# A change to a kernel

A Trainium2 kernel in raw Bass. Each change is traced through the code before it is run; then its result is given, and at the end why.

## The inputs

From the reference program:

~~~python
kernel_name = 'mk_pixart_resid_d1_seqx_r8_b65e8d'
~~~

The reference program's inputs, by name, type and shape:

~~~text
x: float32 [4, 512, 128]
ctx_1024: float32 [4, 77, 128]
condB_tau: float32 [4]
fside_BxS2_0: float32 [4, 77]
L0_xcond_Wq: float32 [128, 128]
L0_xcond_bq: float32 [128]
L0_xcond_Wk: float32 [128, 128]
L0_xcond_bk: float32 [128]
L0_xcond_Wv: float32 [128, 128]
L0_xcond_bv: float32 [128]
L0_xcond_Wo: float32 [128, 128]
L0_xcond_bo: float32 [128]
L0_ffn_expert_sel: float32 [64, 128]
L0_ffn_keys: float32 [64, 128, 128]
L0_ffn_values: float32 [64, 128, 128]
~~~

## The kernel

This version passes the check below. Parts that the changes do not touch are left out, as marked.

~~~python
from contextlib import ExitStack
import concourse.bass as bass
from concourse import mybir
F32 = mybir.dt.float32
BF16 = mybir.dt.bfloat16
F32R = mybir.dt.float32r
I32 = mybir.dt.int32
U32 = mybir.dt.uint32
ALU = mybir.AluOpType
ACT = mybir.ActivationFunctionType
AX = mybir.AxisListType
P = 128
B, L, D = 4, 512, 128
S = 77
H, E = 16, 8
# ... lines 16 to 25 stand in the diff
GROUPS = 2
BG = B // GROUPS
TG = T * BG
CAP = TG * TOPK + NE
CH = 4
# ... lines 31 to 35 left out
def block_kernel(nc, x, ctx_in, tau, fside, Wq, bq, Wk, bk, Wv, bv, Wo, bo, esel, keys, values, out, xs, ys):
    xf = x.rearrange("b l d -> (b l) d")
    of = out.rearrange("b l d -> (b l) d")
    with ExitStack() as stack:
        def sb(name, shape, dt=F32):
            return stack.enter_context(nc.sbuf_tensor(name, shape, dt))
        def sem(name):
            return stack.enter_context(nc.semaphore(name))
        x_sb = sb("x_sb", [P, NT, D])
        x1_sb = x_sb
# ... lines 46 to 75 stand in the diff
        jcol = sb("jcol", [P, 1])
        gbase = sb("gbase", [P, 1])
        zeros64 = sb("zeros64", [P, NE])
# ... lines 79 to 82 left out
        ve1 = sb("ve1", [P, T])
# ... lines 84 to 96 stand in the diff
        ve2 = sb("ve2", [P, T])
        rs2 = sb("rs2", [P, T])
        xn2T = sb("xn2T", [P, L])
# ... lines 100 to 105 left out
        gates = sb("gates", [P, NT * TOPK])
        OH = sb("OH", [P, TG, TOPK, NE])
        ctxT = OH[:].rearrange("p t k e -> p (t k e)")[:, 0:B * RP].rearrange("p (b r) -> p b r", b=B)
        mask = sb("mask", [P, TG, NE], BF16)
        cnt_i = sb("cnt_i", [P, NE], I32)
        cnt_t = sb("cnt_t", [P, NE], I32)
        ntile = sb("ntile", [P, NE])
# ... lines 113 to 119 stand in the diff
        ej = sb("ej", [P, 1])
# ... lines 121 to 128 stand in the diff
        o += B * D
        sel_nat = pt1[0:NE, o:o + D]
        o += D
# ... lines 132 to 143 stand in the diff
        psM = stack.enter_context(nc.psum_tensor("psM", [P, 512], F32))
        mTp = psO[:, 0:256].bitcast(BF16)
        x0_in, x_in, w_in, k_in, v_in = sem("x0_in"), sem("x_in"), sem("w_in"), sem("k_in"), sem("v_in")
# ... lines 147 to 151 left out
        kb_zeroed = sem("kb_zeroed")
        negm_zeroed = sem("negm_zeroed")
        ident_set = sem("ident_set")
        identb_set = sem("identb_set")
        tri_set = sem("tri_set")
        small_set = sem("small_set")
        vm0_set = sem("vm0_set")
        vmask_set = sem("vmask_set")
# ... lines 160 to 166 left out
        wT_sb = sem("wT_sb")
        ctxT_ps = sem("ctxT_ps")
# ... lines 169 to 175 stand in the diff
        dh_set = sem("dh_set")
# ... lines 177 to 184 left out
        vt_sb = sem("vt_sb")
        vb_set = sem("vb_set")
        den_set = sem("den_set")
# ... lines 188 to 192 left out
        xnT_ps = sem("xnT_ps")
# ... lines 194 to 201 stand in the diff
        ve_done = sem("ve_done")
# ... lines 203 to 207 left out
        mT_ps = sem("mT_ps")
# ... lines 209 to 218 stand in the diff
        ln2_aggr = sem("ln2_aggr")
# ... lines 220 to 224 left out
        ex_done = sem("ex_done")
# ... lines 226 to 257 left out
        xg_in = [sem(f"xg_in{k}") for k in range(UN)]
# ... lines 259 to 265 stand in the diff
        def load_rows(sp, m, k):
            sp.dma_start(xg[k], xs[bass.ds(at(m) * (CH * P), CH * P), :].rearrange("(a p) d -> p a d", p=P)
                         ).then_inc(xg_in[k], 16)
        def store_rows(sp, m, k):
            sp.wait_ge(g_y_sb, at(m, 1))
            sp.dma_start(ys[bass.ds(at(m) * (CH * P), CH * P), :].rearrange("(a p) d -> p a d", p=P),
                         yb[k].rearrange("p (a d) -> p a d", a=CH)).then_inc(y_out[k], 16)
        @block.sync
        def _(sp):
            xv = xf.rearrange("(t p) d -> p t d", p=P)
            sp.dma_start(x_sb[:, 0:T], xv[:, 0:T]).then_inc(x0_in, 16)
# ... lines 277 to 282 left out
            half = GROUPS * CAP * P // GROUPS // zr
# ... lines 284 to 291 left out
            for g in range(GROUPS):
# ... lines 293 to 305 left out
                with sp.Fori(lo // UN, hi // UN) as r:
                    for k in range(UN):
                        sp.wait_ge(g_xT_ps, r * UN + (k + 1))
                        load_rows(sp, (r * UN, k + UN), k)
                        store_rows(sp, (r * UN, k), k % 2)
            for k in range(UN):
                store_rows(sp, (0, NCH - UN + k), k % 2)
            with sp.Fori(0, NT // 2) as r:
# ... lines 314 to 320 stand in the diff
        def _(pool):
            g = nc.gpsimd
            g.memset(onesf[:], 1.0).then_inc(ones_set, 1)
            g.memset(onev[:], 1.0).then_inc(ones_set, 1)
            g.memset(onesb[:], 1.0).then_inc(ones_set, 1)
            g.iota(pidx[:], pattern=[[0, 1]], base=0, channel_multiplier=1).then_inc(iota_set, 1)
# ... lines 327 to 334 left out
            g.affine_select(out=ident[:], in_=onesf[:], pattern=[[-1, P]], compare_op=ALU.is_equal, fill=0.0,
                            base=0, channel_multiplier=1).then_inc(ident_set, 1)
# ... lines 337 to 349 stand in the diff
            g.affine_select(out=tri[:], in_=onesb[:], pattern=[[1, P]], compare_op=ALU.is_gt, fill=0.0,
# ... lines 351 to 371 stand in the diff
                g.tensor_tensor(rs[:], ve[:], mhalf[:], ALU.pow).then_inc(done, 1)
            def add_bo(n):
                pool.wait_ge(xn1_ready, n + 1)
                pool.wait_ge(w_in, 16 * NSMALL)
# ... lines 376 to 379 left out
            def scatter(count):
                for _ in range(min(count, len(scatters))):
                    j = scatters.pop(0)
                    g.indirect_dma_start(out=xs[:, :], out_offset=bass.IndirectOffsetOnAxis(ap=slots[:, j:j + 1], axis=0),
# ... lines 384 to 394 stand in the diff
            spread_keys(0, 0)
            add_bo(0)
            rstd(1, ve1, rs1, ve_done, ln1_rstd)
# ... lines 398 to 409 stand in the diff
                    rstd(n - 1, ve2, rs2, ve2_done, ln2_rstd)
                if n + 2 < B:
                    add_bo(n + 2)
                if n >= BG + 1 and (n - 1) % BG == 0:
                    i = (n - 1) // BG - 1
                    pool.wait_ge(slots_done, i + 1)
                    pool.wait_ge(xn2_done, BG * (i + 1))
# ... lines 417 to 419 left out
            for j in range(NT * TOPK):
# ... lines 421 to 424 left out
                if j >= TG * TOPK:
                    pool.wait_ge(acc_done, j - TG * TOPK + 1)
                g.indirect_dma_start(out=gb[:, j % (TG * TOPK), :], out_offset=None, in_=ys[0:(grp + 1) * CAP * P, :],
                                     in_offset=bass.IndirectOffsetOnAxis(ap=slots[:, j:j + 1], axis=0)
                                     ).then_inc(gb_in[j // TOPK % TG], 16)
        @block.scalar
        def _(act):
# ... lines 432 to 475 stand in the diff
            def exp_logits(n, k):
# ... lines 477 to 479 left out
                a.activation(ex[:].rearrange("p t e -> p (t e)"), psM[:, 0:T * NE], ACT.Exp,
                             scale=-1.0).then_inc(ex_done, 1)
# ... lines 482 to 489 stand in the diff
                if more:
                    copy_xnT(n + 1)
                if n < B:
                    copy_shifts(n, k)
# ... lines 494 to 512 stand in the diff
            def copy_ghT(m, k):
                act.wait_ge(g_hT_ps, at(m, 1))
                a.copy(hT[k], psB[k][:]).then_inc(g_hT_sb, 1)
# ... lines 516 to 524 left out
        def _(dve):
# ... lines 526 to 532 left out
            dve.wait_ge(pint_set, 4)
# ... lines 534 to 539 stand in the diff
            v.tensor_scalar(hmask[0:3 * HR], hrow[0:3 * HR], pflt[0:3 * HR, 0:1], None, ALU.is_equal).then_inc(hmask_set, 1)
            dve.wait_ge(isd_set, 1)
            v.tensor_scalar(hmask[3 * HR:P], hrow[3 * HR:P], pflt[3 * HR:P, 2:3], isd[3 * HR:P, 0:1], ALU.is_equal,
# ... lines 543 to 564 left out
            def norm1(n):
                dve.wait_ge(x_in if n else x0_in, 16)
                ln_stats(n, x_tile, st1, ln1_stats)
                ln_aggr(n, st1, mv1, ve1, ln1_stats, ln1_aggr, ve_done)
# ... lines 569 to 581 stand in the diff
                    v.tensor_copy(qs[k][3 * HR:P, gi, :], mTp[gi * HR:(gi + 1) * HR, :]).then_inc(mT_dve, 1)
# ... lines 583 to 589 left out
            def split_max(n, k):
# ... lines 591 to 594 left out
                v.tensor_scalar(negm[:, :, 0:HG], m, -1.0, None, ALU.mult).then_inc(split_hi, 1)
# ... lines 596 to 610 stand in the diff
                v.tensor_tensor(x1_sb[:, bass.ds(n * T, T), :], psM[:].rearrange("p (t d) -> p t d", t=T),
                                x_sb[:, bass.ds(n * T, T), :],
                                ALU.add).then_inc(x1_done, 1)
# ... lines 614 to 618 left out
            def choose(n):
                dve.wait_ge(ex_done, n + 1)
                v.tensor_scalar(wv[:], ex[:], -1.0, -1.0, ALU.mult, ALU.add).then_inc(w_done, 1)
# ... lines 622 to 633 left out
                t0 = n % BG * T
# ... lines 635 to 642 left out
                v.tensor_scalar(gates[:, bass.ds(n * (T * TOPK), T * TOPK)], rgate[:].rearrange("p t k -> p (t k)"),
                                -1.0, None, ALU.mult).then_inc(gates_done, 1)
            def route(i):
                dve.wait_ge(route_ps, i + 1)
                v.tensor_scalar(cnt_i[:], psA[:, 1, 0:NE], float(P - 1), None, ALU.add).then_inc(cnt_done, 1)
# ... lines 648 to 652 left out
                v.tensor_tensor_scan(incl[:], ntile[:], zeros64[:], gbase[:, 0:1], ALU.add, ALU.add).then_inc(incl_done, 1)
                dve.wait_ge(incl_done, i + 1)
                v.tensor_tensor(excl[:], incl[:], ntile[:], ALU.subtract).then_inc(excl_done, 1)
# ... lines 656 to 666 stand in the diff
                dve.wait_ge(slotf_done, i + 1)
                v.tensor_copy(slots[:, bass.ds(i * (TG * TOPK), TG * TOPK)], slotf[:]).then_inc(slots_done, 1)
# ... lines 669 to 671 left out
                v.tensor_scalar(jcol[:], jcol[:], float(CAP), None, ALU.add).then_inc(step_done, 1)
                v.tensor_scalar(gbase[:], gbase[:], float(CAP), None, ALU.add).then_inc(step_done, 1)
# ... lines 674 to 697 left out
            v.tensor_scalar(d3[lastb], dl[lastb], rm[lastb, 1:2], rm[lastb, 2:3], ALU.mult, ALU.add).then_inc(d3_set, 1)
# ... lines 699 to 705 left out
            k3 = K3[lows].rearrange("p g b s -> p g (b s)")
            dve.wait_ge(kTf_set, NG)
# ... lines 708 to 718 stand in the diff
            maxima(0, 0, 0, 2 * T)
            split_max(0, 0)
            for n in range(B + 2):
                k = n % 2
                more = n + 1 < B
# ... lines 724 to 730 stand in the diff
                    route((n - 1) // BG - 1)
                    tile_experts((n - 1) // BG - 1)
                if more:
                    maxima(n + 1, 1 - k, 0, T)
                if 1 <= n <= B:
# ... lines 736 to 748 stand in the diff
                dve.wait_ge(g_h_ps, at(m, 1))
                v.tensor_scalar(hr[k], psA[:, 2 + k, :], 0.0, None, ALU.max).then_inc(g_h_sb, 1)
            def copy_out(m, k, stored):
# ... lines 752 to 754 left out
                v.tensor_copy(yb[k], (psO, psM)[k][:]).then_inc(g_y_sb, 1)
# ... lines 756 to 767 left out
            for i in range(GROUPS):
                for t in range(TG):
                    dve.wait_ge(gb_in[t], (i + 1) * (16 * TOPK))
                    if i or t >= 2:
                        dve.wait_ge(o_out[t % 2], i * (16 * TG // 2) + 16 * (t // 2))
                    for c in range(TOPK):
# ... lines 774 to 781 stand in the diff
            t_ = nc.tensor
            pe.wait_ge(w_in, 16 * NSMALL)
            pe.wait_ge(ident_set, 1)
# ... lines 785 to 790 left out
            t_.transpose(psO[:, 0:NE], sel_nat, ident[0:NE, 0:NE]).then_inc(selT_ps, 1)
            pe.wait_ge(wkS_set, 1)
            pe.wait_ge(ctxT_sb, 1)
            for gi in range(NG):
                t_.matmul(psA[0:3 * HR, gi, 0:B * S].rearrange("p (b s) -> p b s", b=B),
# ... lines 796 to 803 stand in the diff
                for t in range(T):
                    ins = t_.transpose(dst[:, t * P:(t + 1) * P], src[:, t, :], ident[:])
                ins.then_inc(done, 1)
            def turn_xn1(n):
                pe.wait_ge(xn1_ready, n + 1)
# ... lines 809 to 826 stand in the diff
                    ins = t_.matmul(psA[:, gi, 0:R], qs[k][:, gi, t * P:(t + 1) * P], Ks[k][:, gi, 0:R],
                                    start=True, stop=True)
                ins.then_inc(a_ps, 1)
            def shift_rows(n):
                pe.wait_ge(split_lo, n + 1)
                for t in range(T):
                    ins = t_.transpose(mTp[:, t * P:(t + 1) * P],
                                       negm[:, t * NG:(t + 1) * NG, :].rearrange("p g j -> p (g j)"), identb[:])
# ... lines 835 to 872 stand in the diff
                pe.wait_ge(x1_done, n + 1)
                transposes(xn2_sb[:, n * T:(n + 1) * T], psM, xn2T_ps)
# ... lines 875 to 879 left out
            def count(i):
                pe.wait_ge(mask_done, BG * (i + 1))
# ... lines 882 to 889 left out
            def turn_table(i):
                pe.wait_ge(ej_done, i + 1)
                t_.matmul(psA[0:1, 2, 0:CAP], ej[0:CAP, 0:1], ident[0:CAP, 0:CAP], start=True, stop=True
# ... lines 893 to 905 stand in the diff
            pe.wait_ge(identb_set, 1)
# ... lines 907 to 912 stand in the diff
                if more:
# ... lines 914 to 956 stand in the diff
                _, vals = nc.values_load_multi_w_load_instructions(
                    etab[0:1, bass.ds(at(m) * CH, chunks * CH)], engines=(mybir.EngineType.PE,), min_val=0, max_val=NE - 1,
# ... lines 959 to 998 left out
            def step(m, arrived, es_before, es_now):
                base, off = m
# ... lines 1001 to 1037 left out
~~~

## The check

Each version is built for the chip and then run in the instruction-level simulator with its race detector on. The run must end, and the outputs must be finite and agree with the reference within bounds. A version can fail by a data race, a semaphore race, a deadlock, NaN or inf, wrong values, a read of memory that it has not written, or a refusal by the build. The simulator fills memory that was never written with NaN and refuses most reads of bytes that still belong to an earlier tile. The race detector takes semaphore waits and drains, with what follows from them, as order. Queue order serves between TensorE's matmuls and transposes, except in the row-tile case below; on another engine it does not order a compute instruction's write after an earlier compute instruction's read, whatever the distance. It also counts as data races, when nothing orders them, two engines on one PSUM bank and 32-partition quadrant, reads included; two matmuls from different row tiles of one tiling mode into one bank and quadrant; and two Pool instructions in which different Q7 cores both read or both write the same 16 partitions, the cores being counted from each operand's start partition. A wait on an engine's compute instruction covers its earlier compute instructions. Most reads of SBUF or PSUM bytes last written under another tensor's name are refused, padding included.

## Change 1, to the kernel above

~~~diff
--- before.py
+++ after.py
@@ -16,10 +16,10 @@
 HG = 4
 NG = H // HG
 R = HG * S
-NC = (R + P - 1) // P
-RP = NC * P
+TR = R - 2 * P
+RP = 2 * P + P // 2
+NU = NG * 2 + NG // 2
 HR = HG * E
-VW = HG * E + HG
 T = L // P
 NT = B * T
 NE, TOPK = 64, 4
@@ -46,30 +46,33 @@
         xn2_sb = sb("xn2_sb", [P, NT, D])
         keys_sb = sb("keys_sb", [P, NE, P])
         vals_sb = sb("vals_sb", [P, NE, D])
-        wT = sb("wT", [P, 2, D])
+        wT = sb("wT", [P, 4, D])
         selT = sb("selT", [P, NE])
-        bqS = sb("bqS", [3 * HR, NG])
+        bq_col = sb("bq_col", [P, 1])
         bkS = sb("bkS", [3 * HR, NG])
         bv_bc = sb("bv_bc", [P, D])
         bo_bc = sb("bo_bc", [P, D])
         tau_bc = sb("tau_bc", [P, B])
-        wqS = sb("wqS", [P, NG, 3, HR])
-        wkS = sb("wkS", [P, NG, 3, HR])
         K3 = sb("K3", [P, NG, B, S], F32R)
-        Vb = sb("Vb", [P, B, NC, NG, VW])
+        vt = sb("vt", [P, B, 3, D])
+        Vb = sb("Vb", [P, NU, 4, HR])
         ident = sb("ident", [P, P])
         identb = sb("identb", [P, P], BF16)
         onesf = sb("onesf", [P, P])
         onesb = sb("onesb", [P, P], BF16)
         tri = sb("tri", [P, P], BF16)
-        onev = sb("onev", [P, NC, HG])
-        vm0 = sb("vm0", [P, NC, HG])
-        vmask = sb("vmask", [P, NC, HG])
+        onev = sb("onev", [P, 3, HG])
+        vm0 = sb("vm0", [P, 3, HG])
+        vm1 = sb("vm1", [P, HG])
+        vm2 = sb("vm2", [P, HG])
+        vmask = sb("vmask", [P, 4, HG])
+        selq = sb("selq", [P, NG, 6, HR], F32R)
         pidx = sb("pidx", [P, 1], I32)
         pint = sb("pint", [P, 5], I32)
         pflt = sb("pflt", [P, 5])
         hrow = sb("hrow", [P, HG])
         hmask = sb("hmask", [P, HG])
+        isd0 = sb("isd0", [P, 1])
         isd = sb("isd", [P, 1])
         rm = sb("rm", [P, 3])
         iota_e = sb("iota_e", [P, NE])
@@ -84,13 +87,16 @@
         rs1 = sb("rs1", [P, T])
         xn1 = sb("xn1", [P, T, D])
         xnT = sb("xnT", [P, L])
+        qf = xnT
+        qh = sb("qh", [P, L], F32R)
+        ql = sb("ql", [P, L], F32R)
         qs = [sb(f"qs{k}", [P, NG, L], F32R) for k in range(BG)]
-        Ks = [sb(f"Ks{k}", [P, NG, RP], F32R) for k in range(BG)]
+        Ks = [sb(f"Ks{k}", [P, NG, R], F32R) for k in range(BG)]
+        KsT = [sb(f"KsT{k}", [P, NG, P], F32R) for k in range(BG)]
         mx = [sb(f"mx{k}", [P, T, H]) for k in range(BG)]
         negm = sb("negm", [P, T * NG, HR], BF16)
-        PT = [sb(f"PT{k}", [P, NG * NC, L]) for k in range(BG)]
-        rden = sb("rden", [P, 2 * NG, HG])
-        att = sb("att", [P, T, D])
+        PT = [sb(f"PT{k}", [P, NU, L]) for k in range(BG)]
+        rden = sb("rden", [2 * HR, L])
         aT = sb("aT", [P, L])
         st2 = sb("st2", [P, T, 6])
         mv2 = sb("mv2", [P, T, 2])
@@ -113,7 +119,7 @@
         incl = sb("incl", [P, NE])
         excl = sb("excl", [P, NE])
         sbase = sb("sbase", [P, NE])
-        pos = sb("pos", [P, TG, NE])
+        pos = xnT[:].rearrange("p (t e) -> p t e", e=NE)
         slotf = sb("slotf", [P, TG * TOPK])
         slots = sb("slots", [P, NT * TOPK], I32)
         lecmp = sb("lecmp", [P, NE])
@@ -121,8 +127,7 @@
         etab = sb("etab", [1, GROUPS * CAP], I32)
         pt0 = PT[0][:].rearrange("p v l -> p (v l)")
         pt1 = PT[1][:].rearrange("p v l -> p (v l)")
-        vt = pt1[:, 0:B * NC * D].rearrange("p (b c d) -> p b c d", b=B, c=NC)
-        o = B * NC * D
+        o = 0
         w_nat = pt1[:, o:o + 4 * D].rearrange("p (j d) -> p j d", d=D)
         o += 4 * D
         ctx_nat = pt1[0:S, o:o + B * D].rearrange("p (b d) -> p b d", b=B)
@@ -132,12 +137,13 @@
         KTf = pt1[:, o:o + NG * B * S].rearrange("p (g r) -> p g r", g=NG)
         o += NG * B * S
         tau_rep, delta_bc, dl, d3 = [pt1[:, o + j * B * S:o + (j + 1) * B * S] for j in range(4)]
+        wkS = pt1[:, o + 5 * B * S:o + 5 * B * S + NG * 3 * HR].rearrange("p (g r c) -> p g r c", g=NG, r=3)
         dh = pt1[:, o + 4 * B * S:o + 5 * B * S].bitcast(F32R)
         gb = pt0[:, 0:TG * TOPK * D].rearrange("p (j d) -> p j d", d=D)
-        room = [pt1[:, j * CH * P:(j + 1) * CH * P] for j in range(NG * NC)]
+        room = [pt1[:, j * CH * P:(j + 1) * CH * P] for j in range(NU)] + [pt0[:, j * CH * P:(j + 1) * CH * P] for j in range(NU - 2, NU)]
         xg = [room[k].rearrange("p (a d) -> p a d", a=CH) for k in range(UN)]
         xT, hr, hT, yb = room[4:6], room[6:8], room[8:10], room[10:12]
-        ot = [sb(f"ot{k}", [P, D]) for k in range(2)]
+        ot = [xn1[:, k, :] for k in range(2)]
         psA = stack.enter_context(nc.psum_tensor("psA", [P, NG, 512], F32))
         psB = [stack.enter_context(nc.psum_tensor(f"psB{k}", [P, 512], F32)) for k in range(2)]
         psO = stack.enter_context(nc.psum_tensor("psO", [P, 512], F32))
@@ -169,7 +175,6 @@
         ctxT_sb = sem("ctxT_sb")
         selT_ps = sem("selT_ps")
         selT_sb = sem("selT_sb")
-        wqS_set = sem("wqS_set")
         wkS_set = sem("wkS_set")
         isd_set = sem("isd_set")
         tau_set = sem("tau_set")
@@ -194,8 +199,17 @@
         xnT_sb = sem("xnT_sb")
         q_ps = sem("q_ps")
         qh_sb = sem("qh_sb")
+        qf_sb = sem("qf_sb")
+        stack_ps = sem("stack_ps")
+        stack_sb = sem("stack_sb")
+        rden_done = sem("rden_done")
+        isd0_set = sem("isd0_set")
+        selq_zeroed = sem("selq_zeroed")
+        selq_set = sem("selq_set")
+        vb_zeroed = sem("vb_zeroed")
+        vm1_set = sem("vm1_set")
+        vm2_set = sem("vm2_set")
         ql_sb = sem("ql_sb")
-        rows_reset = sem("rows_reset")
         kb_ready = sem("kb_ready")
         mT_act = sem("mT_act")
         mT_dve = sem("mT_dve")
@@ -209,10 +223,7 @@
         b_ps = sem("b_ps")
         exp_done = sem("exp_done")
         o_ps = sem("o_ps")
-        rden_done = sem("rden_done")
         att_done = sem("att_done")
-        aT_ps = sem("aT_ps")
-        aT_sb = sem("aT_sb")
         y_ps = sem("y_ps")
         x1_done = sem("x1_done")
         ln2_stats = sem("ln2_stats")
@@ -259,7 +270,7 @@
         y_out = [sem(f"y_out{k}") for k in range(2)]
         gb_in = [sem(f"gb_in{k}") for k in range(TG)]
         o_out = [sem(f"o_out{k}") for k in range(2)]
-        NSMALL = 16
+        NSMALL = 14
         def at(m, d=0):
             return m[0] + (m[1] + d)
         block = stack.enter_context(nc.Block())
@@ -314,7 +325,7 @@
                 t0 = r * 2
                 for k in range(2):
                     sp.wait_ge(acc_done, t0 * TOPK + (k + 1) * TOPK)
-                    sp.dma_start(of[bass.ds((t0 + k) * P, P), :], ot[k][:]).then_inc(o_out[k], 16)
+                    sp.dma_start(of[bass.ds((t0 + k) * P, P), :], ot[k]).then_inc(o_out[k], 16)
             for k in range(2):
                 sp.wait_ge(o_out[k], 16 * NT // 2)
         @block.gpsimd
@@ -337,13 +348,28 @@
             g.memset(ctxT[:, :, R:RP], 0.0).then_inc(ctxT_zeroed, 1)
             g.affine_select(out=identb[:], in_=onesb[:], pattern=[[-1, P]], compare_op=ALU.is_equal, fill=0.0,
                             base=0, channel_multiplier=1).then_inc(identb_set, 1)
-            g.affine_select(out=vm0[:], in_=onev[:], pattern=[[P, NC], [-S, HG]], compare_op=ALU.is_ge, fill=0.0,
+            g.affine_select(out=vm0[:], in_=onev[:], pattern=[[P, 3], [-S, HG]], compare_op=ALU.is_ge, fill=0.0,
                             base=0, channel_multiplier=1).then_inc(vm0_set, 1)
+            g.affine_select(out=vm1[:], in_=onev[:, 0, :], pattern=[[-S, HG]], compare_op=ALU.is_ge, fill=0.0,
+                            base=P + P // 2, channel_multiplier=1).then_inc(vm1_set, 1)
             pool.wait_ge(vm0_set, 1)
-            g.affine_select(out=vmask[:], in_=vm0[:], pattern=[[-P, NC], [S, HG]], compare_op=ALU.is_ge, fill=0.0,
+            g.affine_select(out=vmask[:, 0:3], in_=vm0[:], pattern=[[-P, 3], [S, HG]], compare_op=ALU.is_ge, fill=0.0,
                             base=S - 1, channel_multiplier=-1).then_inc(vmask_set, 1)
+            pool.wait_ge(vm1_set, 1)
+            g.affine_select(out=vm2[:], in_=vm1[:], pattern=[[S, HG]], compare_op=ALU.is_ge, fill=0.0,
+                            base=S - 1 - P - P // 2, channel_multiplier=-1).then_inc(vm2_set, 1)
+            pool.wait_ge(vm2_set, 1)
+            g.affine_select(out=vmask[:, 3], in_=vm2[:], pattern=[[0, HG]], compare_op=ALU.is_ge, fill=0.0,
+                            base=-(P // 2), channel_multiplier=1).then_inc(vmask_set, 1)
+            g.memset(selq[:].bitcast(F32), 0.0).then_inc(selq_zeroed, 1)
+            g.memset(Vb[:], 0.0).then_inc(vb_zeroed, 1)
+            pool.wait_ge(ident_set, 1)
+            pool.wait_ge(selq_zeroed, 1)
+            eye = ident[:].rearrange("p (g c) -> p g () c", g=NG)
+            g.tensor_copy(selq[:, :, 0:2, :], eye.broadcast_to([P, NG, 2, HR])).then_inc(selq_set, 1)
+            g.tensor_copy(selq[:, :, 4:5, :], eye).then_inc(selq_set, 1)
             for k in range(BG):
-                g.memset(Ks[k][:, :, R:RP].bitcast(F32), 0.0).then_inc(kb_zeroed, 1)
+                g.memset(KsT[k][:].bitcast(F32), 0.0).then_inc(kb_zeroed, 1)
             g.memset(negm[:], 0.0).then_inc(negm_zeroed, 1)
             pool.wait_ge(negm_zeroed, 1)
             g.memset(negm[:, :, 2 * HG:2 * HG + 2], 1.0).then_inc(negm_zeroed, 1)
@@ -351,21 +377,32 @@
                             base=0, channel_multiplier=-1).then_inc(tri_set, 1)
             g.memset(zeros64[:], 0.0).then_inc(small_set, 1)
             g.memset(gbase[:], 0.0).then_inc(small_set, 1)
-            pool.wait_ge(vmask_set, 1)
-            for c in range(NC):
-                g.tensor_copy(Vb[:, :, c, :, HG * E:VW],
-                              vmask[:, c:c + 1, :].rearrange("p a h -> p a () h").broadcast_to([P, B, NG, HG])
-                              ).then_inc(den_set, 1)
+            pool.wait_ge(vmask_set, 2)
+            pool.wait_ge(vb_zeroed, 1)
+            for p in range(NG // 2):
+                for a in range(2):
+                    v0, tail = 5 * p + 2 * a, 5 * p + 4
+                    g.tensor_copy(Vb[:, v0:v0 + 2, 2 + a, :].rearrange("p c (h e) -> p c h e", h=HG),
+                                  vmask[:, 0:2, :].rearrange("p c h -> p c h ()").broadcast_to([P, 2, HG, E])
+                                  ).then_inc(den_set, 1)
+                    g.tensor_copy(Vb[:, tail:tail + 1, 2 + a, :].rearrange("p c (h e) -> p c h e", h=HG),
+                                  vmask[:, 2 + a:3 + a, :].rearrange("p c h -> p c h ()").broadcast_to([P, 1, HG, E])
+                                  ).then_inc(den_set, 1)
             def spread_keys(n, k):
                 pool.wait_ge(k3_set, 1)
                 pool.wait_ge(delta_set, 1)
                 pool.wait_ge(hmask_set, 2)
                 if n >= BG:
-                    pool.wait_ge(b_ps, NG * NC * (n - BG + 1))
+                    pool.wait_ge(b_ps, NU * (n - BG + 1))
                 for gi in range(NG):
-                    ins = g.tensor_tensor(Ks[k][:, gi, 0:R].rearrange("p (h s) -> p h s", h=HG),
-                                          K3[:, gi, n:n + 1, :].bitcast(F32).broadcast_to([P, HG, S]),
-                                          hmask[:].rearrange("p h -> p h ()").broadcast_to([P, HG, S]), ALU.mult)
+                    g.tensor_tensor(Ks[k][:, gi, 0:R].rearrange("p (h s) -> p h s", h=HG),
+                                    K3[:, gi, n:n + 1, :].bitcast(F32).broadcast_to([P, HG, S]),
+                                    hmask[:].rearrange("p h -> p h ()").broadcast_to([P, HG, S]), ALU.mult)
+                for a in range(2):
+                    ins = g.tensor_tensor(KsT[k][:].rearrange("p (b a) c -> p a b c", a=2)[:, a, :, 64 * a:64 * a + TR],
+                                          K3[:].rearrange("p (b a) n s -> p a b n s", a=2)[:, a, :, n, S - TR:S].bitcast(F32),
+                                          hmask[:, HG - 1:HG].rearrange("p h -> p h ()").broadcast_to([P, NG // 2, TR]),
+                                          ALU.mult)
                 ins.then_inc(kb_ready, 1)
             def rstd(n, ve, rs, eps, done):
                 pool.wait_ge(eps, n + 1)
@@ -384,11 +421,20 @@
                                          in_=xn2_sb[:, j // TOPK, :], in_offset=None).then_inc(scattered[j // (TG * TOPK)], 16)
             def spread_values(b):
                 pool.wait_ge(vt_sb, b + 1)
-                for c in range(NC):
-                    ins = g.tensor_tensor(Vb[:, b, c, :, 0:HG * E].rearrange("p g (h e) -> p g h e", h=HG),
-                                          vt[:, b, c, :].rearrange("p (g h e) -> p g h e", g=NG, h=HG),
-                                          vmask[:, c:c + 1, :].rearrange("p a h -> p a h ()").broadcast_to([P, NG, HG, E]),
-                                          ALU.mult)
+                if b:
+                    pool.wait_ge(o_ps, 2 * b)
+                for p in range(NG // 2):
+                    for a in range(2):
+                        cols = slice((2 * p + a) * HR, (2 * p + a + 1) * HR)
+                        v0, tail = 5 * p + 2 * a, 5 * p + 4
+                        g.tensor_tensor(Vb[:, v0:v0 + 2, a, :].rearrange("p c (h e) -> p c h e", h=HG),
+                                        vt[:, b, 0:2, cols].rearrange("p c (h e) -> p c h e", h=HG),
+                                        vmask[:, 0:2, :].rearrange("p c h -> p c h ()").broadcast_to([P, 2, HG, E]),
+                                        ALU.mult)
+                        ins = g.tensor_tensor(Vb[:, tail:tail + 1, a, :].rearrange("p c (h e) -> p c h e", h=HG),
+                                              vt[:, b, 2:3, cols].rearrange("p c (h e) -> p c h e", h=HG),
+                                              vmask[:, 2 + a:3 + a, :].rearrange("p c h -> p c h ()"
+                                                                                 ).broadcast_to([P, 1, HG, E]), ALU.mult)
                 ins.then_inc(vb_set, 1)
             pool.wait_ge(small_set, 1)
             rstd(0, ve1, rs1, ve_done, ln1_rstd)
@@ -398,12 +444,12 @@
             spread_values(0)
             spread_keys(1, 1)
             add_bo(1)
-            for b in range(1, B):
-                spread_values(b)
             for n in range(B + 2):
                 if BG <= n + 1 < B:
                     spread_keys(n + 1, (n + 1) % 2)
                 scatter(12)
+                if 2 <= n <= B:
+                    spread_values(n - 1)
                 if n + 2 < B:
                     rstd(n + 2, ve1, rs1, ve_done, ln1_rstd)
                 if 1 <= n <= B:
@@ -432,44 +478,42 @@
             a = nc.scalar
             with nc.allow_non_contiguous_dma(reason="bias columns and broadcast rows, small"):
                 act.dma_start(sel_nat, esel).then_inc(w_in, 16)
+                act.dma_start(bq_col[:], bq.rearrange("(p a) -> p a", a=1)).then_inc(w_in, 16)
                 for r in range(3):
-                    rows = slice(r * HR, (r + 1) * HR)
-                    act.dma_start(bqS[rows, :], bq.rearrange("(g p) -> p g", p=HR)).then_inc(w_in, 16)
-                    act.dma_start(bkS[rows, :], bk.rearrange("(g p) -> p g", p=HR)).then_inc(w_in, 16)
+                    act.dma_start(bkS[r * HR:(r + 1) * HR, :], bk.rearrange("(g p) -> p g", p=HR)).then_inc(w_in, 16)
                 act.dma_start(bv_bc[:], bv.rearrange("(a d) -> a d", a=1).broadcast_to([P, D])).then_inc(w_in, 16)
                 act.dma_start(bo_bc[:], bo.rearrange("(a d) -> a d", a=1).broadcast_to([P, D])).then_inc(w_in, 16)
                 act.dma_start(tau_bc[:], tau.rearrange("(a d) -> a d", a=1).broadcast_to([P, B])).then_inc(w_in, 16)
                 act.dma_start(delta_bc.rearrange("p (b s) -> p b s", b=B),
                               fside.rearrange("(a b) s -> a b s", a=1).broadcast_to([P, B, S])).then_inc(w_in, 16)
             act.wait_ge(wT_ps, 1)
-            a.copy(wkS[:], psB[0][:, D:2 * D].rearrange("p (g c) -> p g () c", g=NG).broadcast_to([P, NG, 3, HR])
+            a.copy(wkS, psB[0][:, D:2 * D].rearrange("p (g c) -> p g () c", g=NG).broadcast_to([P, NG, 3, HR])
                    ).then_inc(wkS_set, 1)
-            a.copy(wqS[:], psB[0][:, 0:D].rearrange("p (g c) -> p g () c", g=NG).broadcast_to([P, NG, 3, HR])
-                   ).then_inc(wqS_set, 1)
-            a.copy(wT[:].rearrange("p j d -> p (j d)"), psB[0][:, 2 * D:4 * D]).then_inc(wT_sb, 1)
+            a.copy(wT[:].rearrange("p j d -> p (j d)"), psB[0][:]).then_inc(wT_sb, 1)
             def copy_xnT(n):
                 act.wait_ge(xnT_ps, n + 1)
+                if n:
+                    act.wait_ge(ql_sb, n)
                 a.copy(xnT[:], psA[:, NG - 1, :]).then_inc(xnT_sb, 1)
-            def reset_rows(k):
-                act.wait_ge(isd_set, 1)
-                a.copy(qs[k][3 * HR:P].rearrange("p g l -> p (g l)"),
-                       isd[3 * HR:P, 0:1].broadcast_to([HR, NG * L])).then_inc(rows_reset, 1)
-            def high_q(n, k):
+            def copy_q(n):
+                act.wait_ge(q_ps, n + 1)
+                if n:
+                    act.wait_ge(stack_ps, NG * n)
+                a.activation(qh[:], psA[:, 2, :], ACT.Identity, bias=bq_col[:, 0:1]).then_inc(qh_sb, 1)
+                a.activation(qf[:], psA[:, 2, :], ACT.Identity, bias=bq_col[:, 0:1]).then_inc(qf_sb, 1)
+            def copy_stack(n, k):
+                act.wait_ge(isd0_set, 2)
                 for gi in range(NG):
-                    act.wait_ge(q_ps, NG * n + gi + 1)
-                    a.activation(qs[k][0:3 * HR, gi, :], psA[0:3 * HR, gi, :], ACT.Identity,
-                                 bias=bqS[:, gi:gi + 1]).then_inc(qh_sb, 1)
+                    act.wait_ge(stack_ps, NG * n + gi + 1)
+                    a.activation(qs[k][:, gi, :], psA[:, gi, :], ACT.Identity, bias=isd0[:, 0:1]).then_inc(stack_sb, 1)
             def copy_shifts(n, k):
                 act.wait_ge(mT_ps, n + 1)
                 for gi in range(2):
                     a.copy(qs[k][3 * HR:P, gi, :], mTp[gi * HR:(gi + 1) * HR, :]).then_inc(mT_act, 1)
             def exps(n, k, v0, v1):
                 for v in range(v0, v1):
-                    act.wait_ge(b_ps, NG * NC * n + v + 1)
+                    act.wait_ge(b_ps, NU * n + v + 1)
                     a.activation(PT[k][:, v, :], psB[v % 2][:], ACT.Exp, scale=SCALE).then_inc(exp_done, 1)
-            def copy_aT(n, k):
-                act.wait_ge(aT_ps, n + 1)
-                a.copy(aT[:], psM[:]).then_inc(aT_sb, 1)
             def copy_xn2T(n, k):
                 act.wait_ge(xn2T_ps, n + 1)
                 a.copy(xn2T[:], psM[:]).then_inc(xn2T_sb, 1)
@@ -482,8 +526,8 @@
             act.wait_ge(kTf_set, NG)
             a.copy(K3[0:3 * HR].rearrange("p g b s -> p g (b s)"), KTf[0:3 * HR]).then_inc(k3h_set, 1)
             copy_xnT(0)
-            high_q(0, 0)
-            reset_rows(0)
+            copy_q(0)
+            copy_stack(0, 0)
             for n in range(B + 2):
                 k = n % 2
                 more = n + 1 < B
@@ -494,19 +538,15 @@
                 if n >= 2:
                     copy_xn2T(n - 2, 0)
                 if more:
-                    high_q(n + 1, 1 - k)
+                    copy_q(n + 1)
                 if n >= 2:
                     exp_logits(n - 2, 0)
                 if n < B:
-                    exps(n, k, 0, 1)
+                    exps(n, k, 0, 3)
                 if more:
-                    if n:
-                        act.wait_ge(b_ps, NG * NC * n)
-                    reset_rows(1 - k)
+                    copy_stack(n + 1, 1 - k)
                 if n < B:
-                    exps(n, k, 1, NG * NC)
-                if 1 <= n <= B:
-                    copy_aT(n - 1, 0)
+                    exps(n, k, 3, NU)
             def copy_gxT(m, k):
                 act.wait_ge(g_xT_ps, at(m, 1))
                 a.copy(xT[k], psA[:, k, :]).then_inc(g_xT_sb, 1)
@@ -534,6 +574,8 @@
             v.tensor_copy(pflt[:, 0:4], pint[:, 0:4]).then_inc(pflt_set, 1)
             dve.wait_ge(pflt_set, 1)
             v.tensor_scalar(isd[:], pflt[:, 3:4], float(HG), None, ALU.is_equal).then_inc(isd_set, 1)
+            v.memset(isd0[0:3 * HR], 0.0).then_inc(isd0_set, 1)
+            v.tensor_scalar(isd0[3 * HR:P], pflt[3 * HR:P, 3:4], float(HG), None, ALU.is_equal).then_inc(isd0_set, 1)
             v.tensor_scalar(rm[:, 0:1], pflt[:, 1:2], float(2 * HG), None, ALU.is_equal).then_inc(rm_set, 1)
             v.tensor_scalar(rm[:, 1:2], pflt[:, 1:2], float(2 * HG + 1), None, ALU.is_equal).then_inc(rm_set, 1)
             v.tensor_scalar(rm[:, 2:3], pflt[:, 0:1], 0.0, None, ALU.is_equal).then_inc(rm_set, 1)
@@ -569,13 +611,12 @@
                 if n:
                     dve.wait_ge(xnT_ps, n)
                 ln_apply(n, x_tile, xn1, mv1, rs1, ln1_aggr, ln1_rstd, xn1_ready)
-            def low_q(n, k):
-                rows = slice(2 * HR, 3 * HR)
-                for gi in range(NG):
-                    dve.wait_ge(qh_sb, NG * n + gi + 1)
-                    v.scalar_tensor_tensor(out=qs[k][rows, gi, :], in0=psA[rows, gi, :], scalar=bqS[rows, gi:gi + 1],
-                                           in1=qs[k][rows, gi, :].bitcast(F32), op0=ALU.add, op1=ALU.subtract
-                                           ).then_inc(ql_sb, 1)
+            def low_q(n):
+                dve.wait_ge(qh_sb, n + 1)
+                dve.wait_ge(qf_sb, n + 1)
+                if n:
+                    dve.wait_ge(stack_ps, NG * n)
+                v.tensor_tensor(ql[:], qf[:], qh[:].bitcast(F32), ALU.subtract).then_inc(ql_sb, 1)
             def copy_shifts(n, k):
                 dve.wait_ge(mT_ps, n + 1)
                 for gi in range(2, NG):
@@ -596,15 +637,13 @@
                 dve.wait_ge(split_hi, n + 1)
                 v.scalar_tensor_tensor(out=negm[:, :, HG:2 * HG], in0=m, scalar=-1.0, in1=negm[:, :, 0:HG],
                                        op0=ALU.mult, op1=ALU.subtract).then_inc(split_lo, 1)
-            def normalise(n, half):
-                dve.wait_ge(o_ps, 2 * n + half + 1)
-                o = psO[:, 0:2 * NG * VW].rearrange("p (g w) -> p g w", w=VW)
-                v.reciprocal(rden[:], o[:, :, HG * E:VW]).then_inc(rden_done, 1)
-                dve.wait_ge(rden_done, 2 * n + half + 1)
-                v.tensor_tensor(att[:, 2 * half:2 * half + 2, :].rearrange("p t (g h e) -> p (t g) h e", g=NG, h=HG),
-                                o[:, :, 0:HG * E].rearrange("p g (h e) -> p g h e", h=HG),
-                                rden[:].rearrange("p g h -> p g h ()").broadcast_to([P, 2 * NG, HG, E]),
-                                ALU.mult).then_inc(att_done, 1)
+            def normalise(n, p):
+                src = (psO, psM)[p]
+                dve.wait_ge(o_ps, 2 * n + p + 1)
+                v.reciprocal(rden[:], src[2 * HR:P, :]).then_inc(rden_done, 1)
+                dve.wait_ge(rden_done, 2 * n + p + 1)
+                v.tensor_tensor(aT[2 * HR * p:2 * HR * (p + 1), :], src[0:2 * HR, :], rden[:], ALU.mult
+                                ).then_inc(att_done, 1)
             def residual(n):
                 dve.wait_ge(y_ps, n + 1)
                 dve.wait_ge(xb_ready, n + 1)
@@ -656,11 +695,11 @@
                 dve.wait_ge(excl_done, i + 1)
                 v.tensor_scalar(sbase[:], excl[:], float(P), None, ALU.mult).then_inc(base_done, 1)
                 dve.wait_ge(base_done, i + 1)
-                v.tensor_tensor(pos[:], psA[:, 0, :].rearrange("p (t e) -> p t e", t=TG),
+                v.tensor_tensor(pos, psA[:, 0, :].rearrange("p (t e) -> p t e", t=TG),
                                 sbase[:].rearrange("p e -> p () e").broadcast_to([P, TG, NE]), ALU.add
                                 ).then_inc(pos_done, 1)
                 dve.wait_ge(pos_done, i + 1)
-                v.tensor_tensor(OH[:], OH[:], pos[:].rearrange("p t e -> p t () e").broadcast_to([P, TG, TOPK, NE]),
+                v.tensor_tensor(OH[:], OH[:], pos.rearrange("p t e -> p t () e").broadcast_to([P, TG, TOPK, NE]),
                                 ALU.mult).then_inc(prod_done, 1)
                 dve.wait_ge(prod_done, i + 1)
                 v.tensor_reduce(slotf[:], OH[:].rearrange("p t k e -> p (t k) e"), AX.X, ALU.add).then_inc(slotf_done, 1)
@@ -708,11 +747,11 @@
             v.tensor_tensor(k3, KTf[lows], k3.bitcast(F32), ALU.subtract).then_inc(k3_set, 1)
             dve.wait_ge(selT_ps, 1)
             v.tensor_copy(selT[:], psO[:, 0:NE]).then_inc(selT_sb, 1)
-            low_q(0, 0)
+            low_q(0)
             for b in range(B):
                 dve.wait_ge(v_ps, b + 1)
-                v.tensor_tensor(vt[:, b], (psB[0], psB[1])[b % 2][:, 0:NC * D].rearrange("p (c d) -> p c d", c=NC),
-                                bv_bc[:].rearrange("p d -> p () d").broadcast_to([P, NC, D]), ALU.add
+                v.tensor_tensor(vt[:, b], psB[b % 2][:, 0:3 * D].rearrange("p (c d) -> p c d", c=3),
+                                bv_bc[:].rearrange("p d -> p () d").broadcast_to([P, 3, D]), ALU.add
                                 ).then_inc(vt_sb, 1)
             norm1(1)
             dve.wait_ge(negm_zeroed, 2)
@@ -724,7 +763,7 @@
                 if n < B:
                     copy_shifts(n, k)
                 if more:
-                    low_q(n + 1, 1 - k)
+                    low_q(n + 1)
                 if n >= 2:
                     choose(n - 2)
                 if n >= BG + 1 and (n - 1) % BG == 0:
@@ -736,13 +775,12 @@
                     normalise(n - 1, 0)
                 if more:
                     maxima(n + 1, 1 - k, T, 2 * T)
-                if 1 <= n <= B:
-                    normalise(n - 1, 1)
                 if more:
                     split_max(n + 1, 1 - k)
                 if n + 2 < B:
                     norm1(n + 2)
                 if 1 <= n <= B:
+                    normalise(n - 1, 1)
                     residual(n - 1)
                     norm2(n - 1)
             def relu_hidden(m, k):
@@ -774,8 +812,8 @@
                         j = i * (TG * TOPK) + (t * TOPK + c)
                         if c:
                             dve.wait_ge(acc_done, j)
-                        prev = ot[t % 2][:] if c else x1_sb[:, bass.ds(i * TG + t, 1), :].rearrange("p a d -> p (a d)")
-                        v.scalar_tensor_tensor(out=ot[t % 2][:], in0=gb[:, t * TOPK + c, :], scalar=gates[:, bass.ds(j, 1)],
+                        prev = ot[t % 2] if c else x1_sb[:, bass.ds(i * TG + t, 1), :].rearrange("p a d -> p (a d)")
+                        v.scalar_tensor_tensor(out=ot[t % 2], in0=gb[:, t * TOPK + c, :], scalar=gates[:, bass.ds(j, 1)],
                                                in1=prev, op0=ALU.mult, op1=ALU.add).then_inc(acc_done, 1)
         @block.tensor
         def _(pe):
@@ -796,8 +834,11 @@
                           wkS[:, gi].rearrange("p r c -> p (r c)"), ctxT[:, :, 0:S], start=True, stop=True
                           ).then_inc(kT_ps, 1)
             def project_v(b):
-                for c in range(NC):
-                    ins = t_.matmul(psB[b % 2][:, c * D:(c + 1) * D], ctxT[:, b, c * P:(c + 1) * P], wT[:, 0, :],
+                for c in range(2):
+                    t_.matmul(psB[b % 2][:, c * D:(c + 1) * D], ctxT[:, b, c * P:(c + 1) * P], wT[:, 2, :],
+                              start=True, stop=True)
+                for a in range(2):
+                    ins = t_.matmul(psB[b % 2][64 * a:64 * a + 64, 2 * D:3 * D], ctxT[:, b, 2 * P:RP], wT[:, 2, :],
                                     start=True, stop=True)
                 ins.then_inc(v_ps, 1)
             def transposes(src, dst, done):
@@ -809,18 +850,21 @@
                 if n:
                     pe.wait_ge(max_done, 2 * T * n)
                 transposes(xn1, psA[:, NG - 1, :], xnT_ps)
-            def project_q(n, g0, g1):
+            def project_q(n):
                 pe.wait_ge(xnT_sb, n + 1)
-                for gi in range(g0, g1):
-                    t_.matmul(psA[0:3 * HR, gi, :], wqS[:, gi].rearrange("p r c -> p (r c)"), xnT[:], start=True, stop=True
-                              ).then_inc(q_ps, 1)
+                t_.matmul(psA[:, 2, :], wT[:, 0, :], xnT[:], start=True, stop=True).then_inc(q_ps, 1)
+            def stack_q(n, k):
+                pe.wait_ge(ql_sb, n + 1)
+                for gi in range(NG):
+                    t_.matmul(psA[:, gi, :], selq[:, gi, 0:4].rearrange("p r c -> p (r c)"), qh[:], start=True, stop=False)
+                    t_.matmul(psA[:, gi, :], selq[:, gi, 2:6].rearrange("p r c -> p (r c)"), ql[:], start=False, stop=True
+                              ).then_inc(stack_ps, 1)
             def scores_for_max(n, k, u):
                 t, p = u // 2, u % 2
                 if u == 0:
-                    pe.wait_ge(rows_reset, n + 1)
                     pe.wait_ge(kb_ready, n + 1)
                 if u < 2:
-                    pe.wait_ge(ql_sb, NG * n + 2 * p + 2)
+                    pe.wait_ge(stack_sb, NG * n + 2 * p + 2)
                 else:
                     pe.wait_ge(max_done, 2 * T * n + u - 1)
                 for gi in range(2 * p, 2 * p + 2):
@@ -835,38 +879,36 @@
                 ins.then_inc(mT_ps, 1)
             def scores(n, k, v0, v1):
                 for v in range(v0, v1):
-                    g, c = v // NC, v % NC
-                    if v % NC == 0:
-                        if g < 2:
-                            pe.wait_ge(mT_act, 2 * n + g + 1)
-                        else:
-                            pe.wait_ge(mT_dve, 2 * n + g - 1)
+                    p, j = v // 5, v % 5
+                    g, c = 2 * p + j // 2, j % 2
+                    if v == 0 or v == 2:
+                        pe.wait_ge(mT_act, 2 * n + g + 1)
+                    if v == 5 or v == 7:
+                        pe.wait_ge(mT_dve, 2 * n + g - 1)
                     if n or v >= 2:
-                        pe.wait_ge(exp_done, NG * NC * n + v - 1)
-                    t_.matmul(psB[v % 2][:], Ks[k][:, g, c * P:(c + 1) * P], qs[k][:, g, :], start=True, stop=True
-                              ).then_inc(b_ps, 1)
-            def attend(n, k, part):
-                half, a, g0 = part // 4, part // 2 % 2, part % 2 * 2
-                if part == 0:
-                    pe.wait_ge(exp_done, NG * NC * (n + 1))
-                if part % 4 == 0 and (n or part):
-                    pe.wait_ge(att_done, 2 * n + half)
-                for t in (2 * half + a,):
-                    for g in range(g0, g0 + 2):
-                        o = (a * NG + g) * VW
-                        for c in range(NC):
-                            ins = t_.matmul(psO[:, o:o + VW], PT[k][:, g * NC + c, t * P:(t + 1) * P],
-                                            Vb[:, bass.ds(n, 1), c, g, :].rearrange("p a w -> p (a w)"),
-                                            start=(c == 0), stop=(c == NC - 1))
-                if part % 4 == 3:
+                        pe.wait_ge(exp_done, NU * n + v - 1)
+                    if j < 4:
+                        t_.matmul(psB[v % 2][:], Ks[k][:, g, c * P:(c + 1) * P], qs[k][:, g, :], start=True, stop=True
+                                  ).then_inc(b_ps, 1)
+                    else:
+                        t_.matmul(psB[v % 2][:], KsT[k][:, 2 * p, :], qs[k][:, 2 * p, :], start=True, stop=False)
+                        t_.matmul(psB[v % 2][:], KsT[k][:, 2 * p + 1, :], qs[k][:, 2 * p + 1, :],
+                                  start=False, stop=True).then_inc(b_ps, 1)
+            def attend(n, k, v):
+                p, j = v // 5, v % 5
+                if v == 0:
+                    pe.wait_ge(exp_done, NU * (n + 1))
+                    pe.wait_ge(vb_set, n + 1)
+                if v == 5 and n:
+                    pe.wait_ge(ex_done, n)
+                ins = t_.matmul((psO, psM)[p][:], Vb[:, v].rearrange("p r c -> p (r c)"), PT[k][:, v, :],
+                                start=(j == 0), stop=(j == 4))
+                if j == 4:
                     ins.then_inc(o_ps, 1)
-            def turn_attention(n):
+            def project_out(n):
                 pe.wait_ge(att_done, 2 * n + 2)
-                transposes(att, psM, aT_ps)
-            def project_out(n):
-                pe.wait_ge(aT_sb, n + 1)
                 for t in range(T):
-                    ins = t_.matmul(psM[:, t * D:(t + 1) * D], aT[:, t * P:(t + 1) * P], wT[:, 1, :], start=True, stop=True)
+                    ins = t_.matmul(psM[:, t * D:(t + 1) * D], aT[:, t * P:(t + 1) * P], wT[:, 3, :], start=True, stop=True)
                 ins.then_inc(y_ps, 1)
             def turn_xn2(n):
                 pe.wait_ge(xn2_done, n + 1)
@@ -893,13 +935,15 @@
                           ).then_inc(ejT_ps, 1)
             pe.wait_ge(kTf_set, NG)
             turn_xn1(0)
-            pe.wait_ge(wqS_set, 1)
-            project_q(0, 0, NG)
             pe.wait_ge(wT_sb, 1)
+            project_q(0)
             pe.wait_ge(ctxT_zeroed, 1)
-            for b in range(B):
-                if b >= 2:
-                    pe.wait_ge(vt_sb, b - 1)
+            for b in range(2):
+                project_v(b)
+            pe.wait_ge(selq_set, 2)
+            stack_q(0, 0)
+            for b in range(2, B):
+                pe.wait_ge(vt_sb, b - 1)
                 project_v(b)
             for u in range(2 * T):
                 scores_for_max(0, 0, u)
@@ -907,6 +951,8 @@
             pe.wait_ge(vt_sb, B)
             pe.wait_ge(kb_zeroed, BG)
             pe.wait_ge(selT_sb, 1)
+            pe.wait_ge(tri_set, 1)
+            pe.wait_ge(den_set, 2 * NG)
             for n in range(B + 2):
                 k = n % 2
                 more = n + 1 < B
@@ -914,43 +960,36 @@
                     turn_xn1(n + 1)
                 if n < B:
                     if n >= 2:
-                        pe.wait_ge(att_done, 2 * (n - 1))
+                        pe.wait_ge(att_done, 2 * (n - 1) - 1)
                     shift_rows(n)
                 if n >= 2:
                     turn_xn2(n - 2)
                 if more:
-                    project_q(n + 1, 0, 2)
+                    project_q(n + 1)
                 if n >= 2:
                     logits(n - 2)
-                if more:
-                    project_q(n + 1, 2, NG)
                 if n >= BG + 1 and (n - 1) % BG == 0:
                     count((n - 1) // BG - 1)
                     turn_table((n - 1) // BG - 1)
-                if n == 1:
-                    pe.wait_ge(vb_set, B)
-                    pe.wait_ge(den_set, NC)
-                    pe.wait_ge(tri_set, 1)
                 if n < B:
                     scores(n, k, 0, 2)
                     if n:
                         pe.wait_ge(mT_act, 2 * n + 2)
                         pe.wait_ge(mT_dve, 2 * n + 2)
+                if n < B:
+                    scores(n, k, 2, 3)
+                if 1 <= n <= B:
+                    attend(n - 1, 1 - k, 0)
+                    attend(n - 1, 1 - k, 1)
+                if more:
+                    stack_q(n + 1, 1 - k)
                 for u in range(2 * T):
                     if more:
                         scores_for_max(n + 1, 1 - k, u)
                     if 1 <= n <= B:
-                        attend(n - 1, 1 - k, u)
-                    if n < B:
-                        scores(n, k, 2 + u, 3 + u)
-                if n < B:
-                    scores(n, k, 2 + 2 * T, 3 + 2 * T)
-                if 1 <= n <= B:
-                    if n >= 2:
-                        pe.wait_ge(ex_done, n - 1)
-                    turn_attention(n - 1)
-                if n < B:
-                    scores(n, k, 3 + 2 * T, NG * NC)
+                        attend(n - 1, 1 - k, 2 + u)
+                    if n < B and 3 + u < NU:
+                        scores(n, k, 3 + u, 4 + u)
                 if 1 <= n <= B:
                     project_out(n - 1)
             def numbers(m, chunks):
~~~

### Trace

1. The hunks in diff order.
- Constants: TR = 52, RP = 320, NU = 10; NC and VW go.
- SBUF: wT has 4 planes and Vb becomes [P,10,4,32]; bq_col, vt, selq, vm1, vm2, isd0, qh, ql and KsT are new.
- pt0/pt1: vt leaves, wkS enters, room is 10 pieces of pt1 plus 2 of pt0, and ot is xn1[:, k].
- Semaphores: qf_sb, stack_ps/sb, selq_*, vb_zeroed and others come; rows_reset and aT_* go. NSMALL = 14.
- Pool: masks, selq, Vb denominators, KsT, and spread_values moved into the loop.
- ACT: copy_q and copy_stack. DVE: low_q on SBUF, normalise per pair, the second normalise moved later.
- PE: project_v with 64-column tiles, stack_q, paired tails, attend into psO/psM, no turn_attention.

2. Space and views. Growth is wT 1024, vt 6144, selq 3072, qh/ql 4096, KsT 4096 and rden 1920 bytes. Savings are wqS/wkS 3072, Vb 1792, Ks 2432, PT 8192, att 2048, pos 2048 and ot 1024. The net is about zero. pt1 holds 512+512+128+1232+5*308+384 = 4308 of 5120 elements. yb in pt0 starts at 4096, where gb ends. These close.

3. w_in. Old: sel 1, bq 3, bk 3, four others, leaving 5 elsewhere, which is 16. New: 1+1+3+4+5 = 14 = NSMALL. bq_col is read by ACT after q_ps, and PE ran `pe.wait_ge(w_in, 16 * NSMALL)` first. Closed.

4. Masks and values. vmask[:,3] keeps p+192 inside head h with p ≥ 64, so head 3 covers p 64..115. The tail plane of vt is read from psB, which is written on both halves by matmuls to partitions 0:64 and 64:128, with ctxT 308:320 zeroed. KsT columns 0:52 and 64:116 match, since head 3 starts at 231 and S-TR = 25 gives 256. Padding scores are 0, exp gives 1, and Vb is zero there. den_set reaches 2*2*2 = 8 = 2*NG. Closed.

5. Pool order. selq copies follow `pool.wait_ge(selq_zeroed, 1)`. The KsT memsets precede `pool.wait_ge(negm_zeroed, 1)`, a Pool increment that covers them. spread_values(b) overwrites Vb after `pool.wait_ge(o_ps, 2 * b)`; PE's attend waits vb_set n+1. At Pool n=2 it needs o_ps 4? No: b = 1 needs o_ps 2, made in PE iteration 1. b = 2 needs 4 (iteration 2), and b = 3 needs 6 (iteration 3). No cycle appears.

6. The q path. Slots 0:4 of selq are eye, eye, 0, 0 and slots 2:6 are 0, 0, eye, 0. The stacked rows are thus high, high, low, 0, and isd0 adds the two unit rows. `act.wait_ge(ql_sb, n)` guards the next copy_xnT. qh waits stack_ps 4n. stack_q overwrites psA bank 2 after ql_sb, which follows qf_sb. pos in route(0) at n=3 comes after low_q(3), whose ql_sb leads through stack_ps and stack_sb to the maxima. Closed.

7. Scores. Ten b_ps per n. v=4 uses g 0 and 1, and mT_act 2n+2 was waited at v=2. v=5 and v=7 wait mT_dve 2n+1 and 2n+2. ACT's exps 0..2 need b_ps 10n+3; PE's v=2 needs exp_done 10n+1. Then stack_q feeds copy_stack. No deadlock.

8. PSUM for attention. psO: shift_rows(n), then mT_act/mT_dve 2n+2, then attend(n-1) v 0..4. normalise(n-1,0) raises att_done to 2n-1, and the next shift_rows waits exactly 2((n+1)-1)-1 = 2n-1. psM: attend v=5 with argument n-1 waits ex_done n-1, the exp of logits(n-2). project_out waits att_done 2n'+2. Banks close. normalise has one PSUM input and legal starts 0 and 64.

9. rden. One buffer serves both halves:
`v.reciprocal(rden[:], src[2 * HR:P, :])` writes and `v.tensor_tensor(aT[...], src[0:2 * HR, :], rden[:], ALU.mult)` reads. Does anything order the read in normalise(n,0) before the write in normalise(n,1)? The old attend had `pe.wait_ge(att_done, 2 * n + half)` at part 4, so o_ps for the second half followed the first half's multiply. The new attend waits only exp_done and vb_set at v=0 and ex_done at v=5.

10. By iterations. At n=1 and n=2, `more` holds and split_max lies between the halves. Its `dve.wait_ge(split_hi, n + 1)` waits on a later DVE instruction and covers the earlier multiply. At n=3, `more` is false (4 < 4) and n+2 < B is false. maxima, split_max and norm1 all vanish, so the DVE runs:
- wait o_ps 5; reciprocal; wait rden_done 5; multiply reads rden, att_done 5;
- wait o_ps 6; reciprocal writes rden.
The wait for rden_done 5 covers the first reciprocal, not the multiply after it.

11. Could o_ps 6 imply att_done 5? In PE iteration 3, attend(2) v=4 raises o_ps 5 at u=2, v=5 waits ex_done 2, and v=9 raises o_ps 6 at u=7. The scores between wait exp_done, from ACT, which waits b_ps only. vb_set 3 was raised after o_ps 4. None follows att_done 5. The next PE wait on it is project_out's att_done 6, after o_ps 6. The DVE queue does not order a write after an earlier read under the check. n=4 repeats it with o_ps 7 and 8. The path stays open.

12. Crossing between iterations: normalise(n,0) writes rden after residual(n-1) waited y_ps, which PE raised after att_done. aT is covered likewise. ot over xn1 comes long after xnT_ps 4. Those close.

13. Weighing. Build, values and liveness hold as traced. The one open fault is the rden write after read at n=3 and again at n=4. It is independent of the schedule, since no wait exists. The forecast is a data race on rden reported by the detector.

Verdict before the run: it fails with a data race (chance of passing: 8 in 100).

### Result

The version failed with a data race.

~~~text
RaceCondition: Single-core race (core 0)
WRITE(rden) without proper synchronization with prior op READ(rden) which is DVE instruction #217, but this WRITE is only synchronized with DVE instructions through #216.
Prior Instruction I-1521 : DVE TensorTensor wait:S[rden_done]>=5 out=[dt.float32@aT_set:[[512, 64], [1, 512]]] in=[dt.float32@psO_set:[[512, 64], [1, 512]], dt.float32@rden_set:[[512, 64], [1, 512]]] op=AluOpType.mult  update:S[att_done]++1
Current Instruction I-1523 : DVE Reciprocal wait:S[o_ps]>=6 out=[dt.float32@rden_set:[[512, 64], [1, 512]]] in=[dt.float32@psM_set+32768:[[512, 64], [1, 512]]]  update:S[rden_done]++1
~~~

## Trying a fix

Steps 9 to 11 already found this fault. DVE instruction #217 is the multiply of normalise(2, 0), reading rden after rden_done 5. The prior-less write is the reciprocal of normalise(2, 1), at o_ps 6, synchronized only through #216.

~~~diff
--- before.py
+++ after.py
@@ -640,4 +640,6 @@
             def normalise(n, p):
                 src = (psO, psM)[p]
+                if n or p:
+                    dve.wait_ge(att_done, 2 * n + p)
                 dve.wait_ge(o_ps, 2 * n + p + 1)
                 v.reciprocal(rden[:], src[2 * HR:P, :]).then_inc(rden_done, 1)
~~~

Each reciprocal now waits for the att_done count of the preceding multiply, so every reuse of rden is ordered, at n = 3 and n = 4 too. The awaited increment comes from an earlier DVE instruction, so no cycle arises, and no space or final count changes. The remaining risk is a second fault after this point, in the last iterations or the expert phase, where PT, xnT and xn1 storage is reused; the trace found those paths closed. Chance of passing: 85 in 100.

The patched version passed the check.

The run confirms the wait: no race on `rden` is left, and no other fault shows in the check; the patched version was not run on a chip. In the cause, "prior-less write" is false: the message names I-1521 as the prior instruction. The try's last clause claims too much for `PT`: step 2 counted its space, and no step traced the order of the expert phase's writes into it. The patch cures the fault that the check reports; on a chip, by the model named below, it adds no order that these two instructions lacked. The two multiplies and reciprocals of `normalise` now run strictly in turn, and no part of the change is given up. A second `rden` buffer would also separate the two halves, if its space is found: a separate tile takes 2048 more bytes per partition.

## Why change 1 failed

The rule comes from the check: DVE queue order does not order a write after an earlier read.

Before the change, `attend` waited for `att_done` at `2 * n + half` on part 4, so the second half's `o_ps` implied that the first multiply was done. The new `attend` has no such wait.

On a chip (not run) the Trainium skill's Vector engine page holds an instruction whose first PSUM input starts in another quadrant than the last one read. The multiply reads `psO` from partition 0, the reciprocal reads `psM` from 64, so by that model it starts after the multiply finishes. Only the checker objects.

The trace in hindsight. Steps 9 to 11 decided it: the lost `att_done` wait, the empty n=3 branch, and the search for another path from `att_done` 5 to `o_ps` 6. Recounting the sizes (20352 bytes of growth against 20608 saved, apart from small tiles), the 4308 elements, the 14 loads and the 10 `b_ps` per n agrees with the trace. The result confirms step 11: no other path orders the write. The repeat at n=4 (`o_ps` 7 and 8) is not in the printed report, which names one pair; the wait in the patched version covers it as well. The patched version's pass is also consistent with steps 2 to 8, as far as the check reaches.

To carry over. When a reworked schedule drops a cross-engine wait, check each single buffer that one engine reads and then rewrites, above all in the last iterations, where conditional work whose own waits supplied the order falls away.
